# A change to a kernel

A Trainium2 kernel in raw Bass. Each change is traced through the code before it is run; then its result is given, and at the end why.

## The inputs

From the reference program:

~~~python
kernel_name = 'mk_adj_resnorm_d2_adj_r2_edbdba'
_drawn_inputs = setup_inputs
def setup_inputs(seed: int=0):
    np.random.seed(seed)
    _w = jnp.asarray
    def _rec_inputs():
        import jax
        import jax.numpy as jnp
        _gk = jax.random.key(seed)
        x = -0.0005207 + 1.001 * jax.random.normal(jax.random.fold_in(_gk, 1), (8192, 128), jnp.float32)
        _a = jax.random.bernoulli(jax.random.fold_in(_gk, 2), 0.000488281, (8192, 8192))
        _a = jnp.logical_or(_a, jnp.swapaxes(_a, -1, -2))
        _a = jnp.logical_or(_a, jnp.eye(8192, dtype=bool))
        adj = _a.astype(jnp.int32)
        return (x, adj)
    x, adj = _rec_inputs()
    def _L0_gnn_setup():
        import jax, jax.numpy as jnp
        import numpy as np
        ALPHA = 0.2
        MASK_VAL = -9000000000000000.0
        key = jax.random.key(seed)
        k1, k2, k3, k4 = jax.random.split(key, 4)
        N, Fin, Fout = (4096, 128, 128)
        h = jax.random.normal(k1, (N, Fin), dtype=jnp.float32)
        adj = jax.random.randint(k2, (N, N), 0, 2, dtype=jnp.int32)
        W = jax.random.normal(k3, (Fin, Fout), dtype=jnp.float32) * 0.06
        a = jax.random.normal(k4, (2 * Fout, 1), dtype=jnp.float32) * 0.06
        return {'h': h, 'adj': adj, 'W': W, 'a': a}
    _L0_gnn_all = _L0_gnn_setup()
    _L0_gnn_in = {k: v for k, v in _L0_gnn_all.items() if k in ('W', 'a')}
    del _L0_gnn_all
    def _L1_gnn_setup():
        import jax, jax.numpy as jnp
        import numpy as np
        N = 8192
        F_IN = 128
        F_OUT = 128
        key = jax.random.key(seed)
        k1, k2, k3 = jax.random.split(key, 3)
        x = jax.random.normal(k1, (N, F_IN), dtype=jnp.float32)
        adj = jax.random.randint(k2, (N, N), 0, 2, dtype=jnp.int32)
        stdv = np.sqrt(6.0 / (2 * F_IN + F_OUT)).astype(np.float32)
        weight = jax.random.uniform(k3, (2 * F_IN, F_OUT), dtype=jnp.float32, minval=-stdv, maxval=stdv)
        bias = jnp.zeros((F_OUT,), dtype=jnp.float32)
        return {'x': x, 'adj': adj, 'weight': weight, 'bias': bias}
    _L1_gnn_all = _L1_gnn_setup()
    _L1_gnn_in = {k: v for k, v in _L1_gnn_all.items() if k in ('weight', 'bias')}
    del _L1_gnn_all
    return {'x': x, 'adj': adj, 'L0_gnn_W': _L0_gnn_in['W'], 'L0_gnn_a': _L0_gnn_in['a'], 'L1_gnn_weight': _L1_gnn_in['weight'], 'L1_gnn_bias': _L1_gnn_in['bias']}
def setup_inputs(seed=0):
    import zlib
    import numpy as np
    out = dict(_drawn_inputs(seed))
    spreads = {'L1_gnn_bias': (0.0, 0.1)}
    factors = {}
    for name, (base, spread) in spreads.items():
        noise = np.random.default_rng([zlib.crc32(name.encode()), seed]).standard_normal(out[name].shape)
        drawn = base * np.exp(spread * noise) if base else spread * noise
        out[name] = jnp.asarray(drawn.astype(out[name].dtype))
    for name, factor in factors.items():
        out[name] = (out[name] * factor).astype(out[name].dtype)
    return out
~~~

## The kernel

This version passes the check below. Parts that the changes do not touch are left out, as marked.

~~~python
from contextlib import ExitStack
import concourse.bass as bass
from concourse import mybir
ALU = mybir.AluOpType
ACT = mybir.ActivationFunctionType
AX = mybir.AxisListType
F32 = mybir.dt.float32
BF16 = mybir.dt.bfloat16
F16 = mybir.dt.float16
F8 = mybir.dt.float8e4
U16 = mybir.dt.uint16
U8 = mybir.dt.uint8
I32 = mybir.dt.int32
P = 128
BITS = 16
WPT = P // BITS
TPG = 2
GROUP = TPG * P
PAIR = 2
TILES = PAIR * TPG
ROWS = TILES * P
WPR = ROWS // BITS
UNIT = 16
HALF = 8
MASK_SLOTS = 8
EDGE_SLOTS = 4
EDGES = 0x4040
BIG = 2.0 ** 88
X_SCALE = 2.0 ** 11
E_SCALE = 2.0 ** 14
F8_ONE = 2.0 ** -9
WIDEST = 10.0
MASKED = 9e15
ADJ_SLOTS = 4
RING_1 = 4
EPS = 1e-5
ALPHA = 0.2
def adj_resnorm_kernel(nc, x, adj, w0, a0, w1, b1, consts, out):
    N, F = x.shape
    NG = N // GROUP
    NJ = N // P
    UPG = NJ // UNIT
    FD = F + 1
    ROW = 2 * FD
    PITCH = ROW + (-ROW) % 8
    XB = 4
    NX = NJ // XB
    COLS = UNIT * P
    WPU = UNIT * WPR
    NR = N // ROWS
    s_dram = nc.dram_tensor("s_and_t", [2 * NJ, P], F32, kind="Internal").ap()
    wh_dram = nc.dram_tensor("wh_rows", [N, F], F32, kind="Internal").ap()
    x1_dram = nc.dram_tensor("x1_rows", [N, F], F32, kind="Internal").ap()
    parts_dram = nc.dram_tensor("x1_parts", [N, ROW], F16, kind="Internal").ap()
    ctx = ExitStack()
    with ctx:
        def sb(name, shape, dt):
            return ctx.enter_context(nc.sbuf_tensor(name, shape, dt))
        def sem(name):
            return ctx.enter_context(nc.semaphore(name))
# ... lines 61 to 67 left out
        s_row = sb("s_row", [P, 2, GROUP], F32)
        cols = sb("cols", [P, 12, NJ], F32)
# ... lines 70 to 78 left out
        wh_top = sb("wh_top", [P, NX], F32)
# ... lines 80 to 83 left out
        ident = consts_sb[:, 0:P]
        s_col, t_col, t_big, e_col, f_col, u_col, v_col, y_col, uy_col, vy_col, e_den, f_den = \
# ... lines 86 to 94 left out
        wh = words[:, NG // 2:, :].rearrange("p g w -> p (g w)").bitcast(F32)[:, 0:NJ * F]\
# ... lines 96 to 105 left out
        x_t = product[:, 2, 0:2 * XB, :].rearrange("p (k j) f -> p k (j f)", k=2)
        wq, w_turn, a_sb, s_turn, sum_xb = (early_of[n] for n in ("wq", "w_turn", "a_sb", "s_turn", "sum_xb"))
# ... lines 108 to 114 left out
        w1_sb = late[:, 0:2 * F].rearrange("p (k o) -> p k o", k=2)
        bias_row = late[:, 2 * F:3 * F]
        turned = level_ring[:, 0, :, :].rearrange("p j r -> p (j r)").bitcast(F32)[:, 0:2 * TPG * P]
        acc = [ctx.enter_context(nc.psum_tensor(f"acc{k}", [P, 512], F32)) for k in range(2 * TPG)]
        pack_ps = [ctx.enter_context(nc.psum_tensor(f"pack_ps{k}", [P, 512], F32)) for k in range(2)]
        turn_ps = [ctx.enter_context(nc.psum_tensor(f"turn_ps{k}", [P, 512], F32)) for k in range(2)]
        consts_in, w0_in, a0_in, w1_in, bias_in = (sem(n) for n in "consts_in w0_in a0_in w1_in bias_in".split())
        x_in_sem = [sem(f"x_in{k}") for k in range(NX // 2)]
        adj_in = [sem(f"adj_in{c}") for c in range(ADJ_SLOTS)]
        s_row_in = [sem("s_row_in0"), sem("s_row_in1")]
        rows_in, rows1_in = sem("rows_in"), sem("rows1_in")
        parts_in = [sem(f"parts_in{k}") for k in range(NJ // HALF)]
        s_out, x1_out, parts_out, y_out = (sem(n) for n in "s_out x1_out parts_out y_out".split())
        pack_w_ok, ones_ok, half_ok, tail_ok = (sem(n) for n in "pack_w_ok ones_ok half_ok tail_ok".split())
        w0_turned, w_turn_ok, wa_made, wa_ok = (sem(n) for n in "w0_turned w_turn_ok wa_made wa_ok".split())
        x_turned, x_t_ok, wh_made, wh_ok, top_ok = (sem(n) for n in "x_turned x_t_ok wh_made wh_ok top_ok".split())
# ... lines 131 to 133 left out
        neg_ok, y_ok_col, uy_ok, exp_cols_ok, t_big_ok = (sem(n) for n in "neg_ok y_col_ok uy_ok exp_cols_ok t_big_ok".split())
        guard_ok, inv_ok, scale_ok, den_ok, den_hi_ok = (sem(n) for n in "guard_ok inv_ok scale_ok den_ok den_hi_ok".split())
        ef_ok, product_ok, high_ok, e_low_ok, f_low_ok = (
            sem(n) for n in "ef_ok product_ok high_ok e_low_ok f_low_ok".split())
        joined_tiles, joined_ok, packed, words_ok, unpacked = (sem(n) for n in "joined_tiles joined_ok packed words_ok unpacked".split())
        score_ok, mask_ok, mask_used, acc_done, neg_ready = (sem(n) for n in "score_ok mask_ok mask_used acc_done neg_ready".split())
        slot_free, masks_there, sums_read, adj_free = (sem(n) for n in "slot_free masks_there sums_read adj_free".split())
        pos_copied, neg_added, nd_ok, flag_ok, full_ok, inv_den_ok, hidden_ok, exp_in_ok, exp_ok, elu_ok = (
            sem(n) for n in "pos_copied neg_added nd_ok flag_ok full_ok inv_den_ok hidden_ok exp_in_ok exp_ok elu_ok".split())
        y_ok, stats_ok, mv_ok, var_ok, rstd_ok, minus_ok, shift_ok, x1_ok, high_part, low_part = (
            sem(n) for n in "y_ok stats_ok mv_ok var_ok rstd_ok minus_ok shift_ok x1_ok high_part low_part".split())
        fill_ok, relu_ok, scaled_ok = sem("fill_ok"), sem("relu_ok"), sem("scaled_ok")
        (low_ok, spread_ok, wide_ok, wh_saved, wh_out, w_t_in, w_wh_in, w_adj_in, w_x_in, w_stored, w_parts_in, w_step,
         w_max, w_exp, w_turned, w_copied, w_sum, w_hidden, w_elu_in, w_elu, w_y, w_stats, w_mv, w_var, w_rstd, w_x1, w_high,
         w_low, w_masks) = (sem(n) for n in (
# ... lines 149 to 175 left out
        HC = N // 2
        edge_bytes = edge_ring[:, :, :, :].bitcast(F8)
        level_bytes = level_ring[:, :, :, :].bitcast(F8)
        def is_wide(eng):
            eng.wait_ge(wide_ok, 1)
            return eng.value_load(wide_flag[0:1, 0:1], min_val=0, max_val=1)
        block = ctx.enter_context(nc.Block())
        @block.sync
        def _(sp):
            def load_s(g, slot):
                sp.dma_start(s_row[:, slot, :], s_rows[g, :].partition_broadcast(P)).then_inc(s_row_in[slot], 16)
            def store_x1(g):
                sp.wait_ge(x1_ok, TPG * (g + 1))
                sp.dma_start(x1_rows[g], rows_y[:, :, :]).then_inc(x1_out, 16)
                sp.wait_ge(low_part, g + 1)
                sp.dma_start(parts_rows[g], parts[:, :, :]).then_inc(parts_out, 16)
            def load_x(g, first=False):
                if not first:
                    sp.wait_ge(y_ok, g)
                sp.dma_start(rows_x[:, :, :], x_rows[g]).then_inc(rows_in, 16)
            sp.dma_start(consts_sb[:, :], consts).then_inc(consts_in, 16)
            sp.dma_start(wq[:, 0:F], w0).then_inc(w0_in, 16)
            sp.dma_start(a_sb, a0.rearrange("(k f) o -> f (k o)", k=2), allow_slow_non_contiguous=True).then_inc(a0_in, 16)
            for k in range(NX // 2):
                sp.dma_start(x_in[:, 2 * k:2 * k + 2].rearrange("p k j f -> p (k j) f"),
                             x_tiles[:, 2 * XB * k:2 * XB * (k + 1), :]).then_inc(x_in_sem[k], 16)
            sp.wait_ge(s_turn_ok, 1)
            sp.dma_start(s_dram, s_turn).then_inc(s_out, 16)
            sp.wait_ge(s_out, 16)
            load_s(0, 0)
            load_s(1, 1)
            load_x(0, True)
            wide = is_wide(sp)
            with sp.If(wide > 0):
                sp.dma_start(wh_dram.rearrange("(j p) f -> p j f", p=P), wh).then_inc(wh_out, 16)
                sp.wait_ge(wh_out, 16)
            sp.sem_inc(wh_saved, 1)
            def group(g, slot, first=False, s_next=True):
                if s_next:
                    sp.wait_ge(score_ok, 8 * (g + 1))
                    load_s(g + 2, slot)
                if not first:
                    load_x(g)
                    store_x1(g - 1)
# ... lines 220 to 225 left out
            GPH = HALF // TPG
# ... lines 227 to 237 left out
            def wide_loads(i):
                sp.wait_ge(w_max, i + 1)
                sp.dma_start(adj_all, adj_rows[i]).then_inc(w_adj_in, 16)
                sp.wait_ge(w_y, i + 1)
                sp.dma_start(rows_x[:, 0, :], x_tile[i]).then_inc(w_x_in, 16)
# ... lines 243 to 259 left out
            def rows_1(g):
                sp.dma_start(rows_x[:, :, :], x1_rows[g]).then_inc(rows1_in, 16)
            def store_1(g):
                sp.wait_ge(out_ok, TPG * (g + 1))
                sp.dma_start(out_rows[g], rows_y[:, :, :]).then_inc(y_out, 16)
# ... lines 265 to 275 left out
        def _(pool):
            def load_adj(n, c, first=False):
                if not first:
                    pool.wait_ge(packed, UPG * (n - 1) + c + 1)
                    pool.sem_inc(adj_free, 1)
                pool.dma_start(adj_ring[:, c, :, :], adj_tiles[n, :, :, c * COLS:(c + 1) * COLS]).then_inc(adj_in[c], 16)
            pool.memset(minus_half, -0.5).then_inc(half_ok, 1)
            pool.wait_ge(x_in_sem[NX // 2 - 3], 16)
            for c in range(UPG):
                load_adj(0, c, first=True)
            pool.wait_ge(t_top_ok, 1)
            pool.wait_ge(low_ok, 2)
            pool.partition_all_reduce(top_low[:, 2:4], top_low[:, 0:2], P, bass.bass_isa.ReduceOp.max).then_inc(t_max_ok, 1)
            pool.wait_ge(wh_one_ok, 1)
            pool.partition_all_reduce(wh_max, wh_one, P, bass.bass_isa.ReduceOp.max).then_inc(wh_max_ok, 1)
            def inverse_deviation(n, mv_sem, var_sem, rstd_sem):
                pool.wait_ge(half_ok, 1)
                pool.wait_ge(mv_sem, n)
                pool.tensor_scalar(var_eps, mv[:, :, 1], EPS, None, ALU.add).then_inc(var_sem, TPG)
                pool.wait_ge(var_sem, n)
                pool.tensor_tensor(rstd, var_eps, minus_half, ALU.pow).then_inc(rstd_sem, TPG)
            def loads(n, cs):
                for c in cs:
                    load_adj(n, c)
            loads(1, range(UPG))
            inverse_deviation(TPG, mv_ok, var_ok, rstd_ok)
            loads(2, range(UPG))
            with pool.Fori(1, NR - 2) as n:
                inverse_deviation(TPG * PAIR * n, mv_ok, var_ok, rstd_ok)
                loads(n + 2, (0, 1))
                inverse_deviation(TPG * (PAIR * n + 1), mv_ok, var_ok, rstd_ok)
                loads(n + 2, (2, 3))
            with pool.Fori(TPG * PAIR * (NR - 2), TPG * NG + 1, TPG) as n:
                inverse_deviation(n, mv_ok, var_ok, rstd_ok)
            with pool.If(is_wide(pool) > 0):
                with pool.Fori(TPG, TPG * NJ + 1, TPG) as n:
                    inverse_deviation(n, w_mv, w_var, w_rstd)
            with pool.Fori(TPG, TPG * NG + 1, TPG) as n:
                inverse_deviation(n, mv1_ok, var1_ok, rstd1_ok)
        @block.scalar
        def _(act):
            act.wait_ge(w0_turned, 1)
            act.activation(w_turn, turn_ps[0][:, 0:P], ACT.Copy).then_inc(w_turn_ok, 1)
            act.wait_ge(wa_made, 1)
            act.activation(wq[:, F:F + 2], turn_ps[1][:, 0:2], ACT.Copy).then_inc(wa_ok, 1)
            def copy_turned(k):
                act.wait_ge(x_turned, k + 1)
                if k >= 2:
                    act.wait_ge(wh_made, k - 1)
                act.activation(x_t[:, k % 2, :], turn_ps[k % 2][:, :], ACT.Copy, accum_out=x_sums[:, k:k + 1])\
                    .then_inc(x_t_ok, 1)
            def copy_words(n, c):
                act.wait_ge(packed, UPG * n + c + 1)
                act.activation(row_words[:, n, c * WPU:(c + 1) * WPU], pack_ps[c % 2][:, 0:WPU], ACT.Copy)\
                    .then_inc(words_ok, 1)
            copy_turned(0)
            for k in range(1, NX):
                copy_turned(k)
            act.wait_ge(s_turned, 1)
            act.activation(s_turn, turn_ps[0][:, 0:P], ACT.Copy).then_inc(s_turn_ok, 1)
            act.wait_ge(neg_ok, 2)
            act.activation(e_col, t_col, ACT.Exp, bias=neg_t).then_inc(exp_cols_ok, 1)
            act.activation(f_col, t_col, ACT.Exp, bias=neg_ft, scale=ALPHA).then_inc(exp_cols_ok, 1)
            act.wait_ge(t_big_ok, 1)
            def scores(g, slot, h, first=False):
                if not (first and h < MASK_SLOTS):
                    act.wait_ge(mask_used, 8 * g + h + 1)
                    act.sem_inc(slot_free, 1)
                for j in range(HALF):
                    a = act.activation(level_bytes[:, h % MASK_SLOTS, j, :], s_row[:, slot, :], ACT.Relu,
                                       bias=t_big[:, h * HALF + j:h * HALF + j + 1], scale=-BIG,
                                       saturate=False)
                a.then_inc(score_ok, 1)
            def copy_positive(g, first=False):
                if not first:
                    act.wait_ge(elu_ok, g)
                for b in range(TPG):
                    act.wait_ge(acc_done, 3 * g + 2 * b + 1)
                    act.activation(part_sums[:, b, :], acc[2 * b][:, 0:ROW], ACT.Copy,
                                   scale=u_col[:, bass.ds(TPG * g + b, 1)]).then_inc(pos_copied, 1)
            def exponential(g):
                act.wait_ge(exp_in_ok, g + 1)
                act.activation(exp_in, exp_in, ACT.Exp).then_inc(exp_ok, 1)
            def high_parts(g, first=False):
                act.wait_ge(x1_ok, TPG * (g + 1))
                if first:
                    act.wait_ge(tail_ok, 2)
                else:
                    act.wait_ge(parts_out, 16 * g)
                act.activation(parts[:, :, 0:F], rows_y[:, :, :], ACT.Copy, scale=X_SCALE).then_inc(high_part, 1)
            def group(g, slot, loads, next_words, before_last=None, second=False):
                act.wait_ge(s_row_in[slot], 16 * loads)
                for h in range(8):
                    scores(g, slot, h)
                    if second and h == UPG + 1:
                        act.wait_ge(wh_saved, 1)
                        act.wait_ge(e_low_ok, UPG)
                        act.wait_ge(f_low_ok, UPG)
                    if h == 2:
                        copy_positive(g - 1, second)
                    if h == UPG and not second:
                        high_parts(g - 2, before_last)
                    if h % 2 and h // 2 in next_words:
                        copy_words(*next_words[h // 2])
                    if h == 6:
                        exponential(g - 1)
            for c in range(UPG):
                for k in range(2):
                    act.wait_ge(product_ok, 2 * c + k + 1)
                    act.activation(factors[:, k, c * UNIT:(c + 1) * UNIT, 0:F], product[:, (2 * c + k) % 3, :, :],
                                   ACT.Copy)\
                        .then_inc(high_ok, 1)
                if c == 0:
                    act.wait_ge(s_row_in[0], 16)
                if c == 0:
                    copy_words(0, 0)
                for h in (2 * c, 2 * c + 1):
                    scores(0, 0, h, True)
                if c < UPG - 1:
                    copy_words(0, c + 1)
                if c == 0:
                    act.wait_ge(uy_ok, 2)
                    act.activation(u_col, uy_col, ACT.Exp).then_inc(exp_cols_ok, 1)
                    act.activation(v_col, vy_col, ACT.Exp).then_inc(exp_cols_ok, 1)
            group(1, 1, 1, {3: (1, 0)}, second=True)
            group(2, 0, 2, {0: (1, 1), 1: (1, 2), 3: (1, 3)}, before_last=True)
            group(3, 1, 2, {0: (2, 0), 1: (2, 1), 3: (2, 2)})
            with act.Fori(2, NR - 1) as n:
                group(PAIR * n, 0, n + 1, {1: (n, 3), 3: (n + 1, 0)})
                group(PAIR * n + 1, 1, n + 1, {1: (n + 1, 1), 3: (n + 1, 2)})
            group(NG - 2, 0, NR, {1: (NR - 1, 3)})
            group(NG - 1, 1, NR, {})
            high_parts(NG - 2)
            copy_positive(NG - 1)
            exponential(NG - 1)
            high_parts(NG - 1)
            with act.If(is_wide(act) > 0):
                with act.Fori(0, NJ) as i:
# ... lines 414 to 417 left out
                    for q in range(NX):
                        act.wait_ge(w_turned, NX * i + q + 1)
                        act.wait_ge(w_sum, NX * i + q + 1)
                        act.activation(prob_t[q % 2], turn_ps[q % 2][:, :], ACT.Copy).then_inc(w_copied, 1)
                    act.wait_ge(w_elu_in, i + 1)
                    act.activation(mean_row[:, 0:F], mean_row[:, 0:F], ACT.Exp).then_inc(w_elu, 1)
                    act.wait_ge(w_x1, i + 1)
                    act.activation(parts[:, 0, 0:F], rows_y[:, 0, :], ACT.Copy, scale=X_SCALE).then_inc(w_high, 1)
            def copy_sums(g, first=False):
                if first:
                    act.wait_ge(elu_ok, NG)
                else:
                    act.wait_ge(nd1_ok, g)
                act.wait_ge(acc1_done, g + 1)
                act.activation(part_sums[:, 0, :], acc[0][:, 0:ROW], ACT.Copy).then_inc(copied1, 1)
                act.wait_ge(mask1_used, UPG * (g + 1) + RING_1)
                act.activation(part_sums[:, 1, :], acc[1][:, 0:ROW], ACT.Copy).then_inc(copied1, 1)
            def copy_turned_1(g, first=False):
                act.wait_ge(turned1, g + 1)
                if not first:
                    act.wait_ge(proj1_ok, g)
                act.activation(turned, turn_ps[0][:, :], ACT.Copy).then_inc(turned1_ok, 1)
# ... lines 440 to 445 left out
        def _(pe):
# ... lines 447 to 449 left out
            pe.wait_ge(w0_in, 16)
            pe.transpose(turn_ps[0][:, 0:P], wq[:, 0:F], ident).then_inc(w0_turned, 1)
            pe.wait_ge(w_turn_ok, 1)
            pe.wait_ge(a0_in, 16)
            pe.matmul(turn_ps[1][:, 0:2], w_turn, a_sb, start=True, stop=True).then_inc(wa_made, 1)
            pe.wait_ge(wa_ok, 1)
            pe.wait_ge(ones_ok, 1)
            def turn_x(k):
                if k % 2 == 0:
                    pe.wait_ge(x_in_sem[k // 2], 16)
                if k >= 2:
                    pe.wait_ge(x_t_ok, k - 1)
                for j in range(XB):
                    m = pe.transpose(turn_ps[k % 2][:, j * P:(j + 1) * P], x_in[:, k, j, :], ident)
                m.then_inc(x_turned, 1)
            def make_wh(k):
                pe.wait_ge(x_t_ok, k + 1)
                if k >= 2:
                    pe.wait_ge(wh_ok, k - 1)
                for j in range(XB):
                    o = (j % 2) * (F + 2)
                    m = pe.matmul(acc[2 * (k % 2) + j // 2][:, o:o + F + 2], x_t[:, k % 2, j * P:(j + 1) * P], wq,
                                  start=True, stop=True)
                m.then_inc(wh_made, 1)
            def packable(n, c):
                pe.wait_ge(joined_ok, UPG * (n - 1) + c + 1)
                pe.wait_ge(words_ok, UPG * n + c - 1)
            def pack_tile(c, j):
                nibbles = adj_ring[:, c, 0, j * P:(j + 1) * P].bitcast(F8)
                return pe.matmul(pack_ps[c % 2][:, j * WPR:(j + 1) * WPR], nibbles, pack_w[:, 0, :], start=True, stop=True)
            def pack_bits(c):
                pe.wait_ge(adj_in[c], 16)
                if c >= 2:
                    pe.wait_ge(words_ok, c - 1)
                for j in range(UNIT):
                    for t in range(TILES):
                        bits = adj_ring[:, c, t, j * P:(j + 1) * P].bitcast(F8)
                        m = pe.matmul(pack_ps[c % 2][:, j * WPR:(j + 1) * WPR], bits, pack_w[:, t, :],
                                      start=(t == 0), stop=(t == TILES - 1))
                m.then_inc(packed, 1)
            turn_x(0)
            for k in range(NX):
                if k + 1 < NX:
                    turn_x(k + 1)
                make_wh(k)
            pe.wait_ge(wh_ok, NX)
            pe.transpose(turn_ps[0][:, 0:P], cols[:, 0:2, :].rearrange("p k j -> p (k j)"), ident).then_inc(s_turned, 1)
            pe.wait_ge(sum_xb_ok, 1)
            pe.matmul(turn_ps[1][:, 0:F], sum_xb, wq[:, 0:F], start=True, stop=True).then_inc(mean_made, 1)
            pe.wait_ge(pack_w_ok, 2 * TILES - 1)
            pack_bits(0)
            def multiply(g, h, factors_in=False, first=False, pack_chunk=None):
                pe.wait_ge(mask_ok, 8 * g + h + 1)
                pe.sem_inc(masks_there, 1)
                for a in range(2 * TPG):
                    b, neg = a // 2, a % 2
                    if factors_in and a < 2:
                        pe.wait_ge((e_low_ok, f_low_ok)[neg], h // 2 + 1)
                    if h == 0 and not first:
                        pe.wait_ge(neg_added if neg else pos_copied, TPG * (g - 1) + b + 1)
                        pe.sem_inc(sums_read, 1)
                    for j in range(HALF):
                        jj = h * HALF + j
                        mask = level_bytes[:, h % MASK_SLOTS, j, b * P:(b + 1) * P] if neg else \
                            edge_bytes[:, (h // 2) % EDGE_SLOTS, (h % 2) * HALF + j, b * P:(b + 1) * P]
                        m = pe.matmul(acc[a][:, 0:ROW], mask, factors[:, neg, jj, 0:ROW],
                                      start=(jj == 0), stop=(jj == NJ - 1))
                        if h == 7 and a < 2 * TPG - 1 and j == HALF - 1:
                            m.then_inc(acc_done, 1)
                        if a == 2 * TPG - 1 and j == HALF - 1:
                            m.then_inc(mask_used, 1)
                        if pack_chunk is not None and j % 2:
                            w = pack_tile(pack_chunk, (a * HALF + j) // 2)
                if pack_chunk is not None:
                    w.then_inc(packed, 1)
            def group(g, packs):
                for c in range(UPG):
                    for h in (2 * c, 2 * c + 1):
                        n, pack_chunk = packs.get(c, (0, None)) if h % 2 else (0, None)
                        if pack_chunk is not None:
                            packable(n, pack_chunk)
                        multiply(g, h, pack_chunk=pack_chunk)
            pe.wait_ge(den_hi_ok, 4)
            for c in range(UPG):
                if c < UPG - 1:
                    pack_bits(c + 1)
# ... lines 536 to 545 left out
            with pe.If(is_wide(pe) > 0):
                pe.sem_inc(w_sum, 2)
                pe.wait_ge(low_part, NG)
                pe.wait_ge(w_wh_in, 16)
                def wide_turn(i, q):
                    pe.wait_ge(w_copied, NX * i + q + 1)
                    for j in range(XB):
                        tile = prob[q // (NX // 2)][:, (XB * (q % (NX // 2)) + j) * P:(XB * (q % (NX // 2)) + j + 1) * P]
                        m = pe.transpose(turn_ps[q % 2][:, j * P:(j + 1) * P], tile, ident)
                    m.then_inc(w_turned, 1)
# ... lines 556 to 586 left out
            def turn_rows(g, first=False):
                pe.wait_ge(mean1_ok, TPG * (g + 1))
                pe.wait_ge(rows1_in, 16 * (g + 1))
                if not first:
                    pe.wait_ge(turned1_ok, g)
                for k, rows in enumerate((hidden, rows_x)):
                    for b in range(TPG):
                        m = pe.transpose(turn_ps[0][:, (TPG * k + b) * P:(TPG * k + b + 1) * P], rows[:, b, :], ident)
                m.then_inc(turned1, 1)
# ... lines 596 to 607 left out
            def group_1(g, first=False, second=False):
                for c in range(UPG):
                    multiply_1(g, c, first)
                    if c == 0 and not first:
                        turn_rows(g - 1, second)
                    if c == 1 and not first:
                        project(g - 1, second)
# ... lines 615 to 621 left out
        def _(dve):
# ... lines 623 to 627 left out
            for i, (a, e) in enumerate(((0, 0), (0, 1), (1, 0), (1, 1))):
                digit = ident.rearrange("p (a w e) -> p a w e", a=2, e=2)[:, a, :, e]
                weight = 2.0 ** (TILES * (a + 2 * e)) / F8_ONE
                if i:
                    dve.wait_ge(pack_w_ok, i)
                    dve.scalar_tensor_tensor(out=pack_w[:, 0, :], in0=digit, scalar=weight, in1=pack_w[:, 0, :],
                                             op0=ALU.mult, op1=ALU.add).then_inc(pack_w_ok, 1)
                else:
                    dve.tensor_scalar(pack_w[:, 0, :], digit, weight, None, ALU.mult).then_inc(pack_w_ok, 1)
            dve.wait_ge(pack_w_ok, TILES)
            for t in range(1, TILES):
                dve.tensor_scalar(pack_w[:, t, :], pack_w[:, 0, :], 2.0 ** t, None, ALU.mult).then_inc(pack_w_ok, 1)
            def copy_wh(k):
                dve.wait_ge(wh_made, k + 1)
                j0 = XB * k
                for half in range(2):
                    bank = acc[2 * (k % 2) + half][:, 0:2 * (F + 2)].rearrange("p (j f) -> p j f", j=2)
                    dve.tensor_copy(wh[:, j0 + 2 * half:j0 + 2 * half + 2, :], bank[:, :, 0:F])
                    d = dve.tensor_copy(cols[:, 0:2, j0 + 2 * half:j0 + 2 * half + 2],
                                        bank[:, :, F:F + 2].rearrange("p j k -> p k j"))
                d.then_inc(wh_ok, 1)
            def largest_wh(k):
                dve.wait_ge(wh_ok, k + 1)
                dve.tensor_reduce(wh_top[:, k:k + 1], wh[:, XB * k:XB * (k + 1), :], AX.XY,
                                  ALU.max, apply_absolute_value=True).then_inc(top_ok, 1)
            for k in range(NX):
                copy_wh(k)
                if k < NX - 1:
                    largest_wh(k)
            dve.wait_ge(wh_ok, NX)
            dve.tensor_reduce(top_low[:, 0:1], t_col, AX.X, ALU.max).then_inc(t_top_ok, 1)
            dve.tensor_reduce(top_low[:, 1:2], t_col, AX.X, ALU.min).then_inc(low_ok, 1)
            largest_wh(NX - 1)
            dve.wait_ge(low_ok, 1)
            dve.tensor_scalar(top_low[:, 1:2], top_low[:, 1:2], -1.0, None, ALU.mult).then_inc(low_ok, 1)
            dve.wait_ge(top_ok, NX)
            dve.tensor_reduce(wh_one, wh_top[:, :], AX.X, ALU.max).then_inc(wh_one_ok, 1)
            dve.tensor_scalar(t_big, t_col, -BIG, None, ALU.mult).then_inc(t_big_ok, 1)
            dve.wait_ge(x_t_ok, NX)
            dve.tensor_reduce(sum_x, x_sums[:, :], AX.X, ALU.add).then_inc(sum_x_ok, 1)
            dve.wait_ge(sum_x_ok, 1)
            dve.tensor_scalar(sum_xb, ident, 0.0, sum_x, ALU.mult, ALU.add).then_inc(sum_xb_ok, 1)
            dve.wait_ge(t_max_ok, 1)
            dve.tensor_scalar(neg_t, t_max, -1.0, None, ALU.mult).then_inc(neg_ok, 1)
            dve.tensor_scalar(neg_ft, t_max, -ALPHA, None, ALU.mult).then_inc(neg_ok, 1)
            dve.tensor_scalar(t_spread, t_max, top_low[:, 3:4], None, ALU.add).then_inc(spread_ok, 1)
            dve.wait_ge(spread_ok, 1)
            dve.tensor_scalar(wide_flag[:, :], t_spread, WIDEST, None, ALU.is_gt).then_inc(wide_ok, 1)
            dve.wait_ge(wh_max_ok, 1)
            dve.tensor_scalar(wh_one, wh_max, 1e-30, None, ALU.max).then_inc(guard_ok, 1)
            dve.wait_ge(guard_ok, 1)
            dve.reciprocal(inv_wh, wh_one).then_inc(inv_ok, 1)
            dve.wait_ge(inv_ok, 1)
            dve.tensor_scalar(scale_e, inv_wh, E_SCALE, None, ALU.mult).then_inc(scale_ok, 1)
            dve.wait_ge(exp_cols_ok, 2)
            dve.wait_ge(scale_ok, 1)
            for col, den in ((e_col, e_den), (f_col, f_den)):
                dve.tensor_scalar(den, col, E_SCALE, None, ALU.mult).then_inc(den_ok, 1)
                dve.tensor_scalar(col, col, scale_e, None, ALU.mult).then_inc(ef_ok, 1)
            def make_product(n):
                c, k = n // 2, n % 2
                js = slice(c * UNIT, (c + 1) * UNIT)
                if n < 3:
                    dve.wait_ge(ef_ok, k + 1)
                else:
                    dve.wait_ge((e_low_ok, f_low_ok)[(n - 3) % 2], (n - 3) // 2 + 1)
                dve.tensor_tensor(product[:, n % 3, :, :], wh[:, js, :],
                                  (e_col, f_col)[k][:, js].unsqueeze(2).to_broadcast([P, UNIT, F]), ALU.mult)\
                    .then_inc(product_ok, 1)
            def unpack(n, q, c, ring, slot):
                src = row_words[:, n, c * WPU:(c + 1) * WPU].rearrange("p (j w) -> p j w", j=UNIT)
                for b in range(TPG):
# ... lines 700 to 751 left out
            def negative(g, c, k):
                dve.wait_ge(unpacked, UPG * g + c + 1)
                dve.wait_ge(score_ok, 8 * g + 2 * c + k + 1)
                level = level_ring[:, (2 * c + k) % MASK_SLOTS, :, :]
                dve.tensor_tensor(level, level, edge_ring[:, c % EDGE_SLOTS, k * HALF:(k + 1) * HALF, :],
                                  ALU.bitwise_and).then_inc(neg_ready, 1)
            def positive(g, c, k):
                dve.wait_ge(neg_ready, 8 * g + 2 * c + k + 1)
                edges = edge_ring[:, c % EDGE_SLOTS, k * HALF:(k + 1) * HALF, :]
                dve.tensor_tensor(edges, edges, level_ring[:, (2 * c + k) % MASK_SLOTS, :, :], ALU.bitwise_xor)\
                    .then_inc(mask_ok, 1)
            def low_of(n, done):
                c, k = n // 2, n % 2
                js = slice(c * UNIT, (c + 1) * UNIT)
                dve.wait_ge(high_ok, n + 1)
                dve.tensor_tensor(factors[:, k, js, FD:FD + F], product[:, n % 3, :, :], factors[:, k, js, 0:F],
                                  ALU.subtract)\
                    .then_inc(done, 1)
# ... lines 770 to 781 left out
            def add_low_sums(g):
                dve.wait_ge(neg_added, TPG * (g + 1))
                dve.tensor_tensor(nd, nd, row_sums[:, :, FD:ROW], ALU.add).then_inc(nd_ok, 1)
            def fill_empty(g):
                dve.wait_ge(flag_ok, g + 1)
                for b in range(TPG):
                    d = dve.scalar_tensor_tensor(out=nd[:, b, :], in0=mean_row[:, :], scalar=flag[:, b:b + 1],
                                                 in1=nd[:, b, :], op0=ALU.mult, op1=ALU.add)
                d.then_inc(full_ok, 1)
            def divide(g):
                dve.wait_ge(inv_den_ok, g + 1)
                for b in range(TPG):
                    dve.tensor_scalar(hidden[:, b, :], hidden[:, b, :], inv_den[:, b:b + 1], wh_one,
                                      ALU.mult, ALU.mult).then_inc(hidden_ok, 1)
                dve.wait_ge(hidden_ok, TPG * (g + 1))
                dve.tensor_scalar(exp_in, hidden, 0.0, None, ALU.min).then_inc(exp_in_ok, 1)
# ... lines 798 to 809 left out
            def low_parts(g):
                dve.wait_ge(high_part, g + 1)
                dve.scalar_tensor_tensor(out=parts[:, :, FD:FD + F], in0=rows_y[:, :, :], scalar=X_SCALE,
                                         in1=parts[:, :, 0:F], op0=ALU.mult, op1=ALU.subtract).then_inc(low_part, 1)
            def find_empty(g):
                dve.wait_ge(nd_ok, g + 1)
                dve.tensor_scalar(flag, row_sums[:, :, F], 0.0, None, ALU.is_equal).then_inc(flag_ok, 1)
            def invert_sum(g):
                dve.wait_ge(full_ok, g + 1)
                dve.reciprocal(inv_den, row_sums[:, :, F]).then_inc(inv_den_ok, 1)
            def statistics(g, stats_sem, rows_ok=None):
                dve.wait_ge(y_ok if rows_ok is None else rows_ok, g + 1)
                for b in range(TPG):
                    d = dve.bn_stats(stats[:, b, :], rows_y[:, b, :])
                d.then_inc(stats_sem, 1)
            def aggregate(g, stats_sem, mv_sem):
                dve.wait_ge(ones_ok, 1)
                dve.wait_ge(stats_sem, g + 1)
                for b in range(TPG):
                    dve.bn_aggr(mv[:, b, :], stats[:, b, :]).then_inc(mv_sem, 1)
            def normalise(g, rstd_sem, done):
                dve.wait_ge(rstd_sem, TPG * (g + 1))
                for b in range(TPG):
                    dve.tensor_scalar(rows_y[:, b, :], rows_y[:, b, :], mv[:, b, 0:1], rstd[:, b:b + 1],
                                      ALU.subtract, ALU.mult).then_inc(done, 1)
            def group(n, q, joins, second=False, third=False):
                g = PAIR * n + q
                masks(n, q, 0)
                if not second:
                    normalise(g - 2, rstd_ok, x1_ok)
                if 0 in joins:
                    join(*joins[0])
                masks(n, q, 1, "sums", second)
                if 1 in joins:
                    join(*joins[1])
                masks(n, q, 2, "softmax")
                if not second:
                    low_parts(g - 2)
                if 2 in joins:
                    join(*joins[2])
                masks(n, q, 3)
                if 3 in joins:
                    join(*joins[3])
                elu_and_residual(g - 1, second)
# ... lines 854 to 876 left out
            def masks_1(n, q, c):
                dve.wait_ge(mask1_used, UPG * (PAIR * n + q) + c + 1)
                unpack(n, q, c, ring_1, c).then_inc(mask1_ok, 1)
# ... lines 880 to 890 left out
            def add_bias(g, first=False):
                dve.wait_ge(rows1_in, 16 * (g + 1))
                if first:
                    dve.wait_ge(bias_in, 16)
                else:
                    dve.wait_ge(y_out, 16 * g)
                dve.tensor_tensor(rows_y[:, :, :], rows_x[:, :, :], bias_row[:, :].unsqueeze(1).to_broadcast([P, TPG, F]),
                                  ALU.add).then_inc(xb1_ok, 1)
            def output_1(g):
                dve.wait_ge(xb1_ok, g + 1)
                dve.wait_ge(proj1_ok, g + 1)
                dve.tensor_tensor(rows_y[:, :, :], turn_ps[1][:, 0:TPG * F].rearrange("p (b f) -> p b f", b=TPG),
                                  rows_y[:, :, :], ALU.add).then_inc(y1_ok, 1)
                statistics(g, stats1_ok, y1_ok)
                aggregate(g, stats1_ok, mv1_ok)
                normalise(g, rstd1_ok, out_ok)
# ... lines 907 to 917 left out
            def wide_tile(i):
                steps = [0]
                STEPS = 18
                def then(instruction):
                    steps[0] += 1
                    instruction.then_inc(w_step, 1)
                    dve.wait_ge(w_step, STEPS * i + steps[0])
# ... lines 925 to 972 left out
            def group_1(n, q, first=False):
                g = PAIR * n + q
                for c in range(UPG):
                    if c == UPG // 2:
                        means_1(g - 1, first)
                        add_bias(g - 1, first)
                    masks_1(n, q, c)
                output_1(g - 1)
# ... lines 981 to 987 left out
def kernel(x, adj, L0_gnn_W, L0_gnn_a, L1_gnn_weight, L1_gnn_bias):
# ... lines 989 to 998 left out
    for name, a in (("x", x), ("adj", adj), ("w0", L0_gnn_W), ("a0", L0_gnn_a), ("w1", L1_gnn_weight),
# ... lines 1000 to 1002 left out
        args.append(nc.dram_tensor(f"in_{name}", a.shape, _mybir.dt.from_np(a.dtype), kind="ExternalInput").ap())
    args.append(nc.dram_tensor("out_0", x.shape, _mybir.dt.float32, kind="ExternalOutput").ap())
# ... lines 1005 to 1008 left out
~~~

## The check

Each version is built for the chip and then run in the instruction-level simulator with its race detector on. The run must end, and the outputs must be finite and agree with the reference within bounds. A version can fail by a data race, a semaphore race, a deadlock, NaN or inf, wrong values, a read of memory that it has not written, or a refusal by the build. The simulator fills memory that was never written with NaN and refuses most reads of bytes that still belong to an earlier tile.

## Change 1, to the kernel above

~~~diff
--- before.py
+++ after.py
@@ -115,13 +115,15 @@
         w1_sb = late[:, 0:2 * F].rearrange("p (k o) -> p k o", k=2)
         bias_row = late[:, 2 * F:3 * F]
         turned = level_ring[:, 0, :, :].rearrange("p j r -> p (j r)").bitcast(F32)[:, 0:2 * TPG * P]
-        acc = [ctx.enter_context(nc.psum_tensor(f"acc{k}", [P, 512], F32)) for k in range(2 * TPG)]
+        acc_banks = ctx.enter_context(nc.psum_tensor("acc", [P, 2 * TPG, 512], F32))
+        acc = [acc_banks[:, k, :] for k in range(2 * TPG)]
         pack_ps = [ctx.enter_context(nc.psum_tensor(f"pack_ps{k}", [P, 512], F32)) for k in range(2)]
         turn_ps = [ctx.enter_context(nc.psum_tensor(f"turn_ps{k}", [P, 512], F32)) for k in range(2)]
         consts_in, w0_in, a0_in, w1_in, bias_in = (sem(n) for n in "consts_in w0_in a0_in w1_in bias_in".split())
         x_in_sem = [sem(f"x_in{k}") for k in range(NX // 2)]
         adj_in = [sem(f"adj_in{c}") for c in range(ADJ_SLOTS)]
         s_row_in = [sem("s_row_in0"), sem("s_row_in1")]
+        s_spread, s_row_ok, wh_copied = sem("s_spread"), sem("s_row_ok"), sem("wh_copied")
         rows_in, rows1_in = sem("rows_in"), sem("rows1_in")
         parts_in = [sem(f"parts_in{k}") for k in range(NJ // HALF)]
         s_out, x1_out, parts_out, y_out = (sem(n) for n in "s_out x1_out parts_out y_out".split())
@@ -137,12 +139,12 @@
             sem(n) for n in "ef_ok product_ok high_ok e_low_ok f_low_ok".split())
         joined_tiles, joined_ok, packed, words_ok, unpacked = (sem(n) for n in "joined_tiles joined_ok packed words_ok unpacked".split())
         score_ok, mask_ok, mask_used, acc_done, neg_ready = (sem(n) for n in "score_ok mask_ok mask_used acc_done neg_ready".split())
-        slot_free, masks_there, sums_read, adj_free = (sem(n) for n in "slot_free masks_there sums_read adj_free".split())
+        slot_free, masks_there, sums_read, adj_free, bank_free = (
+            sem(n) for n in "slot_free masks_there sums_read adj_free bank_free".split())
         pos_copied, neg_added, nd_ok, flag_ok, full_ok, inv_den_ok, hidden_ok, exp_in_ok, exp_ok, elu_ok = (
             sem(n) for n in "pos_copied neg_added nd_ok flag_ok full_ok inv_den_ok hidden_ok exp_in_ok exp_ok elu_ok".split())
-        y_ok, stats_ok, mv_ok, var_ok, rstd_ok, minus_ok, shift_ok, x1_ok, high_part, low_part = (
-            sem(n) for n in "y_ok stats_ok mv_ok var_ok rstd_ok minus_ok shift_ok x1_ok high_part low_part".split())
-        fill_ok, relu_ok, scaled_ok = sem("fill_ok"), sem("relu_ok"), sem("scaled_ok")
+        y_ok, stats_ok, mv_ok, var_ok, rstd_ok, x1_ok, high_part, low_part = (
+            sem(n) for n in "y_ok stats_ok mv_ok var_ok rstd_ok x1_ok high_part low_part".split())
         (low_ok, spread_ok, wide_ok, wh_saved, wh_out, w_t_in, w_wh_in, w_adj_in, w_x_in, w_stored, w_parts_in, w_step,
          w_max, w_exp, w_turned, w_copied, w_sum, w_hidden, w_elu_in, w_elu, w_y, w_stats, w_mv, w_var, w_rstd, w_x1, w_high,
          w_low, w_masks) = (sem(n) for n in (
@@ -179,6 +181,8 @@
         def is_wide(eng):
             eng.wait_ge(wide_ok, 1)
             return eng.value_load(wide_flag[0:1, 0:1], min_val=0, max_val=1)
+        def wh_banks(k):
+            return acc_banks[:, 2 * (k % 2):2 * (k % 2) + 2, 0:2 * (F + 2)].rearrange("p h (j f) -> p h j f", j=2)
         block = ctx.enter_context(nc.Block())
         @block.sync
         def _(sp):
@@ -202,8 +206,6 @@
             sp.wait_ge(s_turn_ok, 1)
             sp.dma_start(s_dram, s_turn).then_inc(s_out, 16)
             sp.wait_ge(s_out, 16)
-            load_s(0, 0)
-            load_s(1, 1)
             load_x(0, True)
             wide = is_wide(sp)
             with sp.If(wide > 0):
@@ -328,19 +330,38 @@
                 act.wait_ge(packed, UPG * n + c + 1)
                 act.activation(row_words[:, n, c * WPU:(c + 1) * WPU], pack_ps[c % 2][:, 0:WPU], ACT.Copy)\
                     .then_inc(words_ok, 1)
-            copy_turned(0)
-            for k in range(1, NX):
+            def copy_wh(k):
+                act.wait_ge(wh_made, k + 1)
+                act.activation(wh[:, XB * k:XB * (k + 1), :].rearrange("p (h j) f -> p h j f", h=2),
+                               wh_banks(k)[:, :, :, 0:F], ACT.Copy).then_inc(wh_copied, 1)
+            def first_scores(j0, j1):
+                for j in range(j0, j1):
+                    if j % UNIT == 0:
+                        act.wait_ge(t_big_ok, j // UNIT + 1)
+                    a = act.activation(level_bytes[:, j // HALF, j % HALF, :], s_row[:, 0, :], ACT.Relu,
+                                       bias=t_big[:, j:j + 1], scale=-BIG, saturate=False)
+                    if j % HALF == HALF - 1:
+                        a.then_inc(score_ok, 1)
+            for k in range(NX):
                 copy_turned(k)
+                if k == 4:
+                    act.wait_ge(s_spread, 1)
+                    act.activation(s_row[:, :, :].rearrange("p k r -> p (k r)"), pack_ps[1][:, :], ACT.Copy)\
+                        .then_inc(s_row_ok, 1)
+                if k:
+                    copy_wh(k - 1)
+            copy_wh(NX - 1)
+            act.wait_ge(s_row_ok, 1)
+            first_scores(0, 4)
             act.wait_ge(s_turned, 1)
             act.activation(s_turn, turn_ps[0][:, 0:P], ACT.Copy).then_inc(s_turn_ok, 1)
             act.wait_ge(neg_ok, 2)
             act.activation(e_col, t_col, ACT.Exp, bias=neg_t).then_inc(exp_cols_ok, 1)
             act.activation(f_col, t_col, ACT.Exp, bias=neg_ft, scale=ALPHA).then_inc(exp_cols_ok, 1)
-            act.wait_ge(t_big_ok, 1)
-            def scores(g, slot, h, first=False):
-                if not (first and h < MASK_SLOTS):
-                    act.wait_ge(mask_used, 8 * g + h + 1)
-                    act.sem_inc(slot_free, 1)
+            first_scores(4, 10)
+            def scores(g, slot, h):
+                act.wait_ge(mask_used, 8 * g + h + 1)
+                act.sem_inc(slot_free, 1)
                 for j in range(HALF):
                     a = act.activation(level_bytes[:, h % MASK_SLOTS, j, :], s_row[:, slot, :], ACT.Relu,
                                        bias=t_big[:, h * HALF + j:h * HALF + j + 1], scale=-BIG,
@@ -364,7 +385,8 @@
                     act.wait_ge(parts_out, 16 * g)
                 act.activation(parts[:, :, 0:F], rows_y[:, :, :], ACT.Copy, scale=X_SCALE).then_inc(high_part, 1)
             def group(g, slot, loads, next_words, before_last=None, second=False):
-                act.wait_ge(s_row_in[slot], 16 * loads)
+                if not second:
+                    act.wait_ge(s_row_in[slot], 16 * loads)
                 for h in range(8):
                     scores(g, slot, h)
                     if second and h == UPG + 1:
@@ -379,32 +401,28 @@
                         copy_words(*next_words[h // 2])
                     if h == 6:
                         exponential(g - 1)
+            copy_words(0, 0)
             for c in range(UPG):
                 for k in range(2):
                     act.wait_ge(product_ok, 2 * c + k + 1)
                     act.activation(factors[:, k, c * UNIT:(c + 1) * UNIT, 0:F], product[:, (2 * c + k) % 3, :, :],
                                    ACT.Copy)\
                         .then_inc(high_ok, 1)
-                if c == 0:
-                    act.wait_ge(s_row_in[0], 16)
-                if c == 0:
-                    copy_words(0, 0)
-                for h in (2 * c, 2 * c + 1):
-                    scores(0, 0, h, True)
+                first_scores((10, 24, 40, 56)[c], (24, 40, 56, 64)[c])
                 if c < UPG - 1:
                     copy_words(0, c + 1)
                 if c == 0:
                     act.wait_ge(uy_ok, 2)
                     act.activation(u_col, uy_col, ACT.Exp).then_inc(exp_cols_ok, 1)
                     act.activation(v_col, vy_col, ACT.Exp).then_inc(exp_cols_ok, 1)
-            group(1, 1, 1, {3: (1, 0)}, second=True)
-            group(2, 0, 2, {0: (1, 1), 1: (1, 2), 3: (1, 3)}, before_last=True)
-            group(3, 1, 2, {0: (2, 0), 1: (2, 1), 3: (2, 2)})
+            group(1, 1, 0, {3: (1, 0)}, second=True)
+            group(2, 0, 1, {0: (1, 1), 1: (1, 2), 3: (1, 3)}, before_last=True)
+            group(3, 1, 1, {0: (2, 0), 1: (2, 1), 3: (2, 2)})
             with act.Fori(2, NR - 1) as n:
-                group(PAIR * n, 0, n + 1, {1: (n, 3), 3: (n + 1, 0)})
-                group(PAIR * n + 1, 1, n + 1, {1: (n + 1, 1), 3: (n + 1, 2)})
-            group(NG - 2, 0, NR, {1: (NR - 1, 3)})
-            group(NG - 1, 1, NR, {})
+                group(PAIR * n, 0, n, {1: (n, 3), 3: (n + 1, 0)})
+                group(PAIR * n + 1, 1, n, {1: (n + 1, 1), 3: (n + 1, 2)})
+            group(NG - 2, 0, NR - 1, {1: (NR - 1, 3)})
+            group(NG - 1, 1, NR - 1, {})
             high_parts(NG - 2)
             copy_positive(NG - 1)
             exponential(NG - 1)
@@ -466,9 +484,11 @@
                 pe.wait_ge(x_t_ok, k + 1)
                 if k >= 2:
                     pe.wait_ge(wh_ok, k - 1)
+                    pe.wait_ge(top_ok, k - 1)
+                    pe.wait_ge(wh_copied, k - 1)
+                    pe.sem_inc(bank_free, 1)
                 for j in range(XB):
-                    o = (j % 2) * (F + 2)
-                    m = pe.matmul(acc[2 * (k % 2) + j // 2][:, o:o + F + 2], x_t[:, k % 2, j * P:(j + 1) * P], wq,
+                    m = pe.matmul(wh_banks(k)[:, j // 2, j % 2, :], x_t[:, k % 2, j * P:(j + 1) * P], wq,
                                   start=True, stop=True)
                 m.then_inc(wh_made, 1)
             def packable(n, c):
@@ -479,6 +499,8 @@
                 return pe.matmul(pack_ps[c % 2][:, j * WPR:(j + 1) * WPR], nibbles, pack_w[:, 0, :], start=True, stop=True)
             def pack_bits(c):
                 pe.wait_ge(adj_in[c], 16)
+                if c == 1:
+                    pe.wait_ge(s_row_ok, 1)
                 if c >= 2:
                     pe.wait_ge(words_ok, c - 1)
                 for j in range(UNIT):
@@ -487,11 +509,19 @@
                         m = pe.matmul(pack_ps[c % 2][:, j * WPR:(j + 1) * WPR], bits, pack_w[:, t, :],
                                       start=(t == 0), stop=(t == TILES - 1))
                 m.then_inc(packed, 1)
+            def spread_s():
+                pe.wait_ge(wh_ok, 1)
+                for j in range(2 * TPG):
+                    m = pe.matmul(pack_ps[1][:, j * P:(j + 1) * P], s_col[:, j:j + 1].to_broadcast([P, P]), ident,
+                                  start=True, stop=True)
+                m.then_inc(s_spread, 1)
             turn_x(0)
             for k in range(NX):
                 if k + 1 < NX:
                     turn_x(k + 1)
                 make_wh(k)
+                if k == 2:
+                    spread_s()
             pe.wait_ge(wh_ok, NX)
             pe.transpose(turn_ps[0][:, 0:P], cols[:, 0:2, :].rearrange("p k j -> p (k j)"), ident).then_inc(s_turned, 1)
             pe.wait_ge(sum_xb_ok, 1)
@@ -529,6 +559,8 @@
                         if pack_chunk is not None:
                             packable(n, pack_chunk)
                         multiply(g, h, pack_chunk=pack_chunk)
+            pe.wait_ge(top_ok, NX)
+            pe.wait_ge(wh_copied, NX)
             pe.wait_ge(den_hi_ok, 4)
             for c in range(UPG):
                 if c < UPG - 1:
@@ -637,32 +669,32 @@
             dve.wait_ge(pack_w_ok, TILES)
             for t in range(1, TILES):
                 dve.tensor_scalar(pack_w[:, t, :], pack_w[:, 0, :], 2.0 ** t, None, ALU.mult).then_inc(pack_w_ok, 1)
-            def copy_wh(k):
+            def copy_s_t(k):
                 dve.wait_ge(wh_made, k + 1)
-                j0 = XB * k
-                for half in range(2):
-                    bank = acc[2 * (k % 2) + half][:, 0:2 * (F + 2)].rearrange("p (j f) -> p j f", j=2)
-                    dve.tensor_copy(wh[:, j0 + 2 * half:j0 + 2 * half + 2, :], bank[:, :, 0:F])
-                    d = dve.tensor_copy(cols[:, 0:2, j0 + 2 * half:j0 + 2 * half + 2],
-                                        bank[:, :, F:F + 2].rearrange("p j k -> p k j"))
-                d.then_inc(wh_ok, 1)
+                dve.tensor_copy(cols[:, 0:2, XB * k:XB * (k + 1)].rearrange("p k (h j) -> p h j k", h=2),
+                                wh_banks(k)[:, :, :, F:F + 2]).then_inc(wh_ok, 1)
             def largest_wh(k):
-                dve.wait_ge(wh_ok, k + 1)
-                dve.tensor_reduce(wh_top[:, k:k + 1], wh[:, XB * k:XB * (k + 1), :], AX.XY,
+                dve.tensor_reduce(wh_top[:, k:k + 1], wh_banks(k)[:, :, :, 0:F], AX.XYZ,
                                   ALU.max, apply_absolute_value=True).then_inc(top_ok, 1)
+            def scaled_t(c):
+                dve.wait_ge(wh_ok, XB * (c + 1))
+                js = slice(UNIT * c, UNIT * (c + 1))
+                dve.tensor_scalar(t_big[:, js], t_col[:, js], -BIG, None, ALU.mult).then_inc(t_big_ok, 1)
             for k in range(NX):
-                copy_wh(k)
+                copy_s_t(k)
                 if k < NX - 1:
                     largest_wh(k)
+                    if k % XB == XB - 1:
+                        scaled_t(k // XB)
             dve.wait_ge(wh_ok, NX)
             dve.tensor_reduce(top_low[:, 0:1], t_col, AX.X, ALU.max).then_inc(t_top_ok, 1)
             dve.tensor_reduce(top_low[:, 1:2], t_col, AX.X, ALU.min).then_inc(low_ok, 1)
             largest_wh(NX - 1)
+            scaled_t(UPG - 1)
             dve.wait_ge(low_ok, 1)
             dve.tensor_scalar(top_low[:, 1:2], top_low[:, 1:2], -1.0, None, ALU.mult).then_inc(low_ok, 1)
             dve.wait_ge(top_ok, NX)
             dve.tensor_reduce(wh_one, wh_top[:, :], AX.X, ALU.max).then_inc(wh_one_ok, 1)
-            dve.tensor_scalar(t_big, t_col, -BIG, None, ALU.mult).then_inc(t_big_ok, 1)
             dve.wait_ge(x_t_ok, NX)
             dve.tensor_reduce(sum_x, x_sums[:, :], AX.X, ALU.add).then_inc(sum_x_ok, 1)
             dve.wait_ge(sum_x_ok, 1)
@@ -687,6 +719,8 @@
             def make_product(n):
                 c, k = n // 2, n % 2
                 js = slice(c * UNIT, (c + 1) * UNIT)
+                if n == 0:
+                    dve.wait_ge(wh_copied, NX)
                 if n < 3:
                     dve.wait_ge(ef_ok, k + 1)
                 else:
~~~

### Trace

**Step 1. The hunks.** Sizes: N=8192, F=128, NG=32, NJ=64, XB=4, NX=16, NR=16, UPG=4.
- `acc` becomes four views of one PSUM tensor `acc_banks` [P,4,512].
- Semaphores: `s_spread`, `s_row_ok`, `wh_copied`, `bank_free` are added; `minus_ok`, `shift_ok`, `fill_ok`, `relu_ok`, `scaled_ok` are dropped.
- `wh_banks(k)` views acc banks 2(k%2) and 2(k%2)+1, columns 0:260.
- SP loses `load_s(0, 0)` and `load_s(1, 1)`.
- ACT gains `copy_wh`, `first_scores` and a copy of `pack_ps[1]` to `s_row`; load counts drop by one.
- PE `make_wh` gains three waits and `bank_free`; `pack_bits(1)` waits on `s_row_ok`; `spread_s` is new; two waits precede the first multiplies.
- DVE: `copy_s_t` replaces `copy_wh`, `largest_wh` reads PSUM, `scaled_t` makes `t_big` in quarters, `make_product(0)` waits on `wh_copied`.

**Step 2. Bank geometry.** One bank is 512 fp32, and each index of `acc_banks` is one bank's worth. The matmul output `wh_banks(k)[:, j // 2, j % 2, :]` is 130 columns at 0 or 130, the old `o`. It stays inside one bank, and PSUM use is unchanged at 4+2+2 banks. Reads across two banks by one instruction are allowed by the Trainium skill's Advanced Engine Details page.

**Step 3. Semaphore names.** Five go and four come. No printed line uses a dropped name; the left-out lines cannot be checked. `bank_free` has no waiter in the printed lines.

**Step 4. Values of `s_row`.** `spread_s` uses lhsT[k,m] = s[128j+k] and rhs = identity, so out[m,n] = s[128j+n]. For j=0..3 this gives nodes 0..511, which is `s_row` flattened as (2,256). Columns 0..3 of `s_col` come from `copy_s_t(0)`, and `pe.wait_ge(wh_ok, 1)` covers them. The step-0 stationary operand is read from SBUF in fp32. `pack_ps[1]` has no earlier printed user, and its next one waits `s_row_ok`.

**Step 5. Load counts.** Does slot 0 still match? `load_s(g + 2, slot)` for g=0 waits score_ok≥8 and brings `s_row_in[0]` to 16; group 2 waits 16·1. Group 4 (n=2) waits 32, the second load of that slot. Group 30 waits 15·16; loads for groups 2,4,...,30 number 15. Slot 1 gives the same for 3,...,31. Group 1 uses the spread copy, and ACT has already waited `s_row_ok`. The load of group 3 into slot 1 waits score_ok≥16, after group 1 has read it. The counts agree.

**Step 6. Progress of the prologue.** Can PE and ACT lock?
- PE order: turn 0, turn 1, make 0, turn 2, make 1, turn 3, make 2, spread, turn 4, make 3.
- ACT order: copy_turned 0, 1, copy_wh 0, copy_turned 2, copy_wh 1, copy_turned 3, copy_wh 2, copy_turned 4, the spread copy, copy_wh 3.
- make 2 needs x_t_ok 3, wh_copied 1, top_ok 1 and wh_ok 1. ACT reaches copy_turned 2 with x_turned 3 and wh_made 1, both available.
- make 3 needs x_t_ok 4 and wh_copied 2, both produced before ACT waits on s_spread.
- copy_turned 4 needs turn 4, which follows `spread_s`; `spread_s` needs only DVE's wh_ok 1.
- Middle trip: make 8 needs wh_copied 7, from copy_wh(6), issued after copy_turned(7). turn 8 precedes make 8 and needs x_t_ok 7.
- Last: make 15 needs wh_copied 14, issued before copy_wh(14). Nothing cycles.

**Step 7. `t_big` and first scores.** `scaled_t(0..2)` run at k=3,7,11 with wh_ok≥4,8,12; `scaled_t(3)` follows the loop with wh_ok≥16. Each wait covers 16 columns. `first_scores` waits t_big_ok 1 at j=0, 2 at j=16, 3 at j=32, 4 at j=48. Ranges 0-4, 4-10, 10-24, 24-40, 40-56, 56-64 tile all 64, and eight `score_ok` increments result. After each c the finished scores are at least those of the old order, so DVE gets no later input relative to the products. `copy_words(0, 0)` now precedes the first product wait, and it needs `pack_bits(0)`, which depends on nothing later on ACT.

**Step 8. Early writes of `level_ring`.** `first_scores(0, 4)` now precedes the write of `s_turn` and may precede the PE read of `wq` for `mean_made`. Whether these early buffers share bytes with `level_ring` is in left-out lines. `x_in` is safe in any placement, since `copy_wh(15)` waited wh_made 16 and PE's transposes precede that.

**Step 9. Readers of `wh`.** Its writer moved to ACT. `make_product(0)` waits wh_copied 16. The SP save to `wh_dram` follows `s_turn_ok`, an ACT increment issued after `copy_wh(15)` on a FIFO engine. The PE reuse of the accumulators waits `top_ok` and `wh_copied` at NX, with wh_ok NX already met. No overlap of bytes is left open.

**Step 10. DVE shapes.** `copy_s_t` moves (h,j,k) = (2,2,2) into columns 4k..4k+3. The reduction runs over h, j and f into one column, one PSUM input. Its dropped wait on `wh_ok` is not needed, since it reads PSUM made at wh_made k+1, already waited by `copy_s_t(k)`.

**Step 11. Two engines in one bank.** Before the change only DVE read the `acc` banks in this phase. Now ACT runs `act.wait_ge(wh_made, k + 1)` then reads `wh_banks(k)[:, :, :, 0:F]`. DVE runs `dve.wait_ge(wh_made, k + 1)` then reads `wh_banks(k)[:, :, :, F:F + 2]`, and then 0:F in `largest_wh`. Is anything between them?
- For k=0 both use banks 0 and 1 on all 128 partitions. ACT's waits are x_turned, wh_made and, for k=4, s_spread; DVE's are wh_made and, in `scaled_t`, its own wh_ok. Neither waits on `wh_copied`, `wh_ok` or `top_ok` of the other.
- For k=7, banks 2 and 3, it is the same. For k=15 `largest_wh(15)` is delayed by small reductions, still unordered with `copy_wh(15)`.
- The extra waits in `make_wh` order PE writes behind both readers, and do not separate the readers.

The Trainium skill's PSUM page says that ScalarE and VectorE in the same bank and quadrant at once raise `PSUM_COLLISION`, reads against reads included, and colliding reads mostly return wrong data. Both engines are released by the same increment; ACT reads 512 elements per partition and DVE 8 and then 512, so overlap is likely on many of the 16 trips. This is an unordered bank conflict. Whether the detector counts two reads is not shown by the code.

**Step 12. Weighing.** Counts, addresses, lifetimes and progress close. The one fault standing in the printed lines is step 11, present on every k and met first at k=0. If the detector ignores read pairs, the version should run through with right values, the aliasing of step 8 being the remaining unseen risk. The forecast is a report of a PSUM bank conflict between `copy_wh` on ACT and the DVE reads, held with moderate confidence.

Verdict before the run: it fails with a data race (chance of passing: 45 in 100).

### Result

The version failed with a data race.

~~~text
PsumBankConflict: PSUM bank conflict (core 0): Activation READ(acc) and the earlier DVE READ(acc) both use PSUM bank 0, partitions 0-31, and nothing orders them: the earlier instruction is DVE instruction #13 and engine Activation is only synchronized with DVE instructions through #1.
Prior Instruction I-5373 : DVE TensorReduce out=[dt.float32@wh_top_set:[[16, 128], [1, 1]]] in=[dt.float32@acc_set:[[2048, 128], [512, 2], [130, 2], [1, 128]]] op=AluOpType.max axis=AxisListType.XYZ apply_absolute_value=True  update:S[top_ok]++1
Current Instruction I-453 : ACT Activation wait:S[wh_made]>=1 out=[dt.float32@words_set+8192:[[16384, 128], [1, 512]]] in=[dt.float32@acc_set:[[2048, 128], [512, 2], [130, 2], [1, 128]], 0, 1, 0] func=ActivationFunctionType.Copy  update:S[wh_copied]++1
~~~

## Trying a fix

Step 11 found this fault at k=0: the message's DVE #13 is `largest_wh(0)` (`top_ok`), ACT I-453 is `copy_wh(0)`, in bank 0. A repair that keeps both engines on these banks must order each pair; a `top_ok` wait in `copy_wh` covers both DVE reads. No other printed pair shows this slip.

~~~diff
--- before.py
+++ after.py
@@ -333,4 +333,5 @@
             def copy_wh(k):
                 act.wait_ge(wh_made, k + 1)
+                act.wait_ge(top_ok, k + 1)
                 act.activation(wh[:, XB * k:XB * (k + 1), :].rearrange("p (h j) f -> p h j f", h=2),
                                wh_banks(k)[:, :, :, 0:F], ACT.Copy).then_inc(wh_copied, 1)
~~~

`copy_wh(k)` now follows `copy_s_t(k)` and `largest_wh(k)`; reuse of the banks is already ordered by the waits in `make_wh`. `largest_wh(k)` needs only `wh_made` k+1, which rests on `copy_turned(k)` and `copy_wh(k-2)`, both earlier on ACT, so no cycle arises, k=15 included. `top_ok` is raised by DVE alone, in order. What remains is step 8: early writes of `level_ring` over buffers placed in left-out lines. Chance of passing: 80 in 100.

The patched version passed the check.

The pass confirms that ordering ACT behind DVE clears the report and hangs nothing; it was not run on a chip. The patch cures the fault: the two readers of each bank pair are now ordered. It gives up the overlap of `copy_wh(k)` with `largest_wh(k)`, and keeps the split between the engines. A wait on `wh_copied` k+1 in `copy_s_t` is another place, not tried.

## Why change 1 failed

The deciding rule is in the Trainium skill's PSUM page: two engines in one bank and quadrant collide, reads against reads included. It measured ScalarE-read with VectorE-read raising the error and mostly returning wrong data, so overlapping reads would go wrong on a chip too (not run). Before the change DVE alone read these banks in this phase, so its own queue kept its reads apart.

The trace in hindsight. The forecast was right, and step 11 decided it. One count in step 1 is false, without bearing on the verdict: `make_wh` gains two waits, on `top_ok` and `wh_copied`, not three; its wait on `wh_ok` was there before the change. The open doubt in step 11, whether the detector counts two reads, is settled: it does. Step 8 left the sharing of early buffers with `level_ring` to left-out lines; the patched version leaves `first_scores(0, 4)` where the change put it, and passed. It does not bring back step 3's dropped semaphore names either.

To carry over. When a PSUM evacuation is split between ScalarE and VectorE, check that semaphores order the two engines' accesses to each bank and quadrant, reads included, against each other, not only the matmul before them and the matmul after them.
